# A change to a kernel

A Trainium2 kernel in raw Bass. Each change is traced through the code before it is run; then its result is given, and at the end why.

## The inputs

From the reference program:

~~~python
kernel_name = 'mk_gnn_preln_d4_gnn_r8_20fe96'
~~~

The reference program's inputs, by name, type and shape:

~~~text
x: float32 [6250, 128]
src: int32 [106250]
dst: int32 [106250]
L0_gnn_mlp_w1: float32 [256, 64]
L0_gnn_mlp_b1: float32 [64]
L0_gnn_mlp_w2: float32 [64, 1]
L0_gnn_mlp_b2: float32 [1]
L0_gnn_conv_w: float32 [128, 128]
L0_gnn_conv_b: float32 [128]
L1_gnn_W1: float32 [128, 256]
L1_gnn_b1: float32 [256]
L1_gnn_W2: float32 [256, 128]
L1_gnn_b2: float32 [128]
L2_gnn_Wm1: float32 [128, 256]
L2_gnn_bm1: float32 [256]
L2_gnn_Wm2: float32 [256, 128]
L2_gnn_bm2: float32 [128]
L2_gnn_Wn1: float32 [256, 256]
L2_gnn_bn1: float32 [256]
L2_gnn_Wn2: float32 [256, 128]
L2_gnn_bn2: float32 [128]
L3_gnn_W0: float32 [128, 128]
L3_gnn_b0: float32 [128]
L3_gnn_W1: float32 [128, 128]
L3_gnn_b1: float32 [128]
L3_gnn_W2: float32 [128, 128]
L3_gnn_b2: float32 [128]
~~~

## The kernel

This version passes the check below. Parts that the changes do not touch are left out, as marked.

~~~python
import concourse.bass as bass
from concourse import mybir
from contextlib import ExitStack
P = 128
N = 6250
E = 106250
D = 128
MH = 64
HID = 256
EPS = 1e-5
WIN_SHIFT = 7
NW = -(-N // P)
NB = NW
T = -(-E // P)
TC = -(-T // P)
TPAD = TC * P
STEPS = T + NW - 1
S = 4
# ... lines 19 to 30 left out
PARTS = 3
MB = 4
MC = -(-NW // MB)
STAT = ((0, 24), (24, NW))
X_PIECES = ((0, 12), (12, 24), (24, 36), (36, N // P))
# ... lines 36 to 57 left out
GROUP_OF = [next(g for g, (w0, w1) in enumerate(GROUP) if w0 <= w < w1) for w in range(DB)]
# ... lines 59 to 74 left out
for n, (w0, w1) in enumerate(SETS):
# ... lines 76 to 82 left out
DONE = [u for u, unit in enumerate(UNITS) if unit[4] in ("whole", "late")]
NUMBER = {u: k for k, u in enumerate(DONE)}
# ... lines 85 to 100 left out
for u, (q, w, c0, c1, kind) in enumerate(UNITS):
# ... lines 102 to 109 left out
for t, (u, c0, c1, n) in enumerate(SUBS):
    START.setdefault(u, t)
    END[u] = t
PIECE_LAST = {n: t for t, (u, c0, c1, n) in enumerate(SUBS) if n is not None}
# ... lines 114 to 128 left out
for k, u in enumerate(DONE):
# ... lines 130 to 161 left out
def after(eng, sem, value):
    if value > 0:
        eng.wait_ge(sem, value)
def pipeline(count, stages):
    for at in range(count + max(lag for lag, _ in stages)):
        for lag, stage in stages:
            if 0 <= at - lag < count:
                stage(at - lag)
def build(nc, a, out):
# ... lines 171 to 173 left out
    table = nc.dram_tensor("table", (NW * P, MH + D), f32, kind="Internal").ap()
# ... lines 175 to 177 left out
    edge_list = [nc.dram_tensor(n, (TPAD, P), i32, kind="Internal").ap() for n in ("src_list", "dst_list")]
# ... lines 179 to 181 left out
    with ExitStack() as ctx, ExitStack() as early:
        def sb(name, shape, dt=f32, at=ctx):
            return at.enter_context(nc.sbuf_tensor(name, shape, dt))
        def sem(name):
            return ctx.enter_context(nc.semaphore(name))
        acc = sb("acc", [P, NB, D])
        needed = sb("needed", [P, EARLIER], i32)
        scattering = sb("scattering", [P, KPAD + KPAD // 2])
        place = scattering[:, 0:KPAD].bitcast(i32)
        count16 = scattering[:, KPAD:].bitcast(f16)
        x_rows = scattering[:, 0:XR * WIDE * D].rearrange("p (r b d) -> p r b d", r=XR, b=WIDE)
        carry_of = sb("carry_of", [P, DB])
        dinv = sb("dinv", [P, 2, NB])
        ident = sb("ident", [P, P])
        stats = sb("stats", [P, MB, nc.vector.BN_STATS_DIM])
        moments = sb("moments", [P, MB, nc.vector.BN_AGGR_DIM])
        rstd = sb("rstd", [P, MB])
        group_iota = sb("group_iota", [P, WIDE * P], f16)
# ... lines 200 to 205 stand in the diff
        dst_rest = room[:, at:at + MB * MH].rearrange("p (b m) -> p b m", b=MB)
        at += MB * MH
        node_stats = room[:, at:at + NW * nc.vector.BN_STATS_DIM].rearrange("p (b c) -> p b c", b=NW)
        at += NW * nc.vector.BN_STATS_DIM
        node_moments = room[:, at:at + NW * nc.vector.BN_AGGR_DIM].rearrange("p (b c) -> p b c", b=NW)
        at += NW * nc.vector.BN_AGGR_DIM
        node_rstd = room[:, at:at + NW]
        at += NW
        shift = room[:, at:at + P]
        at += P
        upto = room[:, at:at + P // 2].bitcast(bf16)
        at += P // 2
        ones_b = room[:, at:at + P // 2].bitcast(bf16)
        at += P // 2
        corner = room[:, at:at + P]
        assert at + P <= DB * P // 2
# ... lines 222 to 234 left out
        w_mlp_cat = sb("w_mlp_cat", [P, 2 * MH], f32, early)
        b_mlp1 = sb("b_mlp1", [P, MH], f32, early)
        w_mlp2 = sb("w_mlp2", [P, MH], f32, early)
# ... lines 238 to 243 left out
        dst_mlp = sb("dst_mlp", [P, NB, PARTS, MH], bf16, early)
# ... lines 245 to 277 left out
        with ExitStack() as first:
            step_iota = sb("step_iota", [P, KPAD], f32, first)
            window_f = sb("window_f", [P, KPAD], f32, first)
            under_rows = sb("under_rows", [P, RING * S * (MH + D) - 2 * KPAD], f32, first)
# ... lines 282 to 297 left out
        with ExitStack() as turned:
            rows_0 = sb("rows_0", [P, RING, S, MH + D], f32, turned)
            onehot_b = sb("onehot_b", [P, HELD, S, P], bf16, turned)
            onehot_t = sb("onehot_t", [P, 2, S, P], bf16, turned)
            pre = sb("pre", [P, 2, S, MH], f32, turned)
            gelu = sb("gelu", [P, 2, S, MH], f32, turned)
            scaled = sb("scaled", [P, 2, S, MH], f32, turned)
# ... lines 305 to 320 left out
        rows_i = lists[:, :, :, :]
# ... lines 322 to 330 left out
        src_mlp = spot[:, REACHED:REACHED + NW * MH].rearrange("p (b m) -> p b m", b=NW)
        assert 3 * TC * P + TC * P // 2 <= REACHED and REACHED + NW * MH <= NB * D
        ps = ctx.enter_context(nc.psum_tensor("ps", [P, 4096], f32))
        BANK = 512
# ... lines 335 to 338 left out
        ps_mlp = ps[:, 4 * BANK:6 * BANK].rearrange("p (r s m) -> p r s m", r=2, m=MH)
        ps_deg = ps[:, 6 * BANK:6 * BANK + NW * (PARTS + 1)]
        ps_inv = ps[:, 4 * BANK:6 * BANK].rearrange("p (r n) -> p r n", r=2)[:, :, 0:S * DB].rearrange("p r (s c) -> p r s c", s=S)
        ps_node_t = ps[:, 0:2 * BANK].rearrange("p (r n) -> p r n", r=2)
        ps_node = ps[:, 2 * BANK:4 * BANK].rearrange("p (r b d) -> p r b d", r=2, b=MB)
# ... lines 344 to 362 left out
        GCN3C = dict(kind="last", conv=w_conv["L3_gnn_W2"], b=b_row["L3_gnn_b2"])
        LAYER = [GCN1, MESSAGE, UPDATE, GCN3A, GCN3B, GCN3C]
        pads_set = sem("pads_set")
        rows_in = sem("rows_in")
        lists_stored = sem("lists_stored")
        iotas = sem("iotas")
        prep = sem("prep")
        reached_set = sem("reached_set")
        tiles_counted = sem("tiles_counted")
        tile_of_set = sem("tile_of_set")
        steps_in = sem("steps_in")
        rows_set = sem("rows_set")
        edges_turned = sem("edges_turned")
        steps_set = sem("steps_set")
        x_in = [sem(f"x_in{k}") for k in range(2)]
        node_weights_in = sem("node_weights_in")
# ... lines 379 to 385 stand in the diff
        node_multiplied = sem("node_multiplied")
        first_parts = sem("first_parts")
        node_taken = sem("node_taken")
        src_mlp_set = sem("src_mlp_set")
        node_table_stored = sem("node_table_stored")
        conv_fed = sem("conv_fed")
        conv_scaled = sem("conv_scaled")
        conv_turned = sem("conv_turned")
        conv_turned_sb = sem("conv_turned_sb")
        conv_multiplied = sem("conv_multiplied")
        conv_taken = sem("conv_taken")
        conv_variances = sem("conv_variances")
        conv_roots = sem("conv_roots")
        conv_normed = sem("conv_normed")
        conv_first = sem("conv_first")
        conv_written = sem("conv_written")
        slotted = sem("slotted")
        cleared = sem("cleared")
        acc_set = sem("acc_set")
# ... lines 405 to 456 left out
        x_new = sem("x_new")
        merged = sem("merged")
        reduced = sem("reduced")
        neg_set = sem("neg_set")
        spare_set = sem("spare_set")
        sourced = sem("sourced")
        turned = sem("turned")
        turn_taken = sem("turn_taken")
        aux_set = sem("aux_set")
        other_set = sem("other_set")
        upped = sem("upped")
        hidden_set = sem("hidden_set")
        downed = sem("downed")
        d_taken = sem("d_taken")
        tabled = sem("tabled")
        d_var = sem("d_var")
# ... lines 473 to 479 stand in the diff
            return [(a, b) for a, b in ((c0, w), (w + 1, c1)) if a < b] if c0 <= w < c1 else [(c0, c1)]
        ZEROINGS = sum(len(zeroings(w, half)) for w in range(BLOCKS) for half in range(2)) + DB + 1
        block = ctx.enter_context(nc.Block())
        def node_blocks(i):
            return i * MB, min((i + 1) * MB, NW)
        def rows_gathered(eng, g):
            eng.wait_ge(gathered[g % RING], 16 * S * (g // RING + 1))
        def counted(g):
            return range(COLS * g // GROUPS, COLS * (g + 1) // GROUPS)
        def windows(g, engine):
            at = window_of[READ_FROM:READ_FROM + 1, bass.ds(g * S, S)]
            return nc.values_load_multi_w_load_instructions(
                at, engines=[engine], min_val=0, max_val=NW - 1,
                skip_runtime_bounds_check_because="a step's window is at most the last one, as the merge path has it")[1]
        SPARE_PIECES = {}
        for n, (u, c0, c1) in enumerate(PIECES):
# ... lines 496 to 527 left out
        def stored_parts(k):
            q, g, w0, w1, kind = place_of(k)
            return [(w0, w1 - 1, P), (w1 - 1, w1, N - (w1 - 1) * P)] if q == LAYERS - 1 and w1 == DB else [(w0, w1, P)]
        def kept_before(n):
            return 16 * sum(len(stored_parts(X_USES[m])) for m in range(n % XR, n, XR))
        @block.sync
        def _(sp):
            full = (TC - 1) * P
            rest_rows = E // P - full
            whole = N // P
            for e, name in enumerate(("src", "dst")):
                sp.dma_start(rows_i[:, e, 0:TC - 1, :],
                             a[name][0:full * P].rearrange("(c p j) -> p c j", p=P, j=P)).then_inc(rows_in, 16)
            sp.wait_ge(pads_set, 2)
            for e, name in enumerate(("src", "dst")):
                sp.dma_start(rows_i[0:rest_rows, e, TC - 1, :],
                             a[name][full * P:(full + rest_rows) * P].rearrange("(p j) -> p j", j=P)).then_inc(rows_in, 16)
# ... lines 545 to 556 stand in the diff
                sp.wait_ge(h_set, i + 1)
                sp.dma_start(to[:, :, MH:MH + D], h[:, b0:b1, :]).then_inc(node_table_stored, 16)
                sp.wait_ge(src_mlp_set, i + 1)
                sp.dma_start(to[:, :, 0:MH], src_mlp[:, b0:b1, :]).then_inc(node_table_stored, 16)
                if i == STEPS_READ:
                    sp.wait_ge(low_set, 1)
                    sp.dma_start(low_list.rearrange("(c p) j -> p c j", p=P), low_b[:, :, :]).then_inc(low_stored, 16)
            sp.wait_ge(zero_set, 2)
            for g in range(GROUPS):
                rows_gathered(sp, g)
                sp.dma_start(h_rows[g].rearrange("p (s d) -> p s d", s=S), rows_0[:, g % RING, :, MH:MH + D]).then_inc(rows_kept[g % RING], 16)
                sp.wait_ge(onehots, g + 1)
                sp.dma_start(onehot_list[g].rearrange("p (s e) -> p s e", s=S), onehot_b[:, g % HELD, :, :]).then_inc(onehot_kept[g % HELD], 16)
                w = g // 2
                if w < BLOCKS:
                    for c0, c1 in zeroings(w, g % 2):
                        sp.dma_start(adj_rows[w, :, c0 * P:c1 * P], zero16[:, 0:(c1 - c0) * P]).then_inc(zeroed, 16)
# ... lines 574 to 591 left out
            for i in range(MC):
                b0, b1 = node_blocks(i)
                sp.wait_ge(conv_taken, i + 1)
                sp.dma_start(x_list[b0 * P:b1 * P, :].rearrange("(b p) d -> p b d", p=P), x[:, b0:b1, :]).then_inc(x_stored, 16)
            for n, (u, c0, c1) in enumerate(PIECES):
# ... lines 597 to 614 left out
            sp.wait_ge(node_table_stored, 32 * MC)
            sp.wait_ge(low_stored, 16)
            sp.wait_ge(lists_stored, 32)
# ... lines 618 to 620 left out
        def _(pool):
# ... lines 622 to 631 left out
            nc.gpsimd.affine_select(out=ident[:, :], in_=ones[:, :], compare_op=ALU.is_equal, fill=0.0, base=0,
# ... lines 633 to 638 left out
            nc.gpsimd.tensor_copy(ident_b[:, :], ident[:, :]).then_inc(iotas, 1)
            nc.gpsimd.tensor_copy(window_iota_b[:, :], window_iota[:, :]).then_inc(iotas, 1)
            nc.gpsimd.affine_select(out=shift[:, :], in_=ident[:, :], compare_op=ALU.not_equal, fill=-1.0, base=1,
# ... lines 642 to 655 left out
            nc.gpsimd.tensor_copy(ident16[:, :], ident[:, :]).then_inc(zero_set, 1)
            nc.gpsimd.memset(zero16[:, :], 0.0).then_inc(zero_set, 1)
            pool.wait_ge(tile_of_set, 1)
            pool.wait_ge(lists_stored, 32)
            for e in range(2):
                for c in range(TC):
                    nc.gpsimd.indirect_dma_start(out=rows_s[:, e, c, :], out_offset=None, in_=edge_list[e][:, :],
# ... lines 663 to 678 left out
            pool.wait_ge(node_table_stored, 32 * MC)
# ... lines 680 to 704 left out
                                       ).then_inc(x_kept[n % XR], 16)
                    else:
                        pool.dma_start(to[b0 * P:b0 * P + some, :], x_rows[0:some, n % XR, b0 - w0, :]).then_inc(x_kept[n % XR], 16)
            for s in range(S):
                pool.wait_ge(scattered[s], 16 * SCATTERS)
            pool.wait_ge(x_stored, 16 * MC)
            pipeline(len(X_USES), [(0, load_x), (1, store_x)])
        @block.scalar
        def _(act):
            node_loads = [(w_mlp_cat[:, 0:MH], a["L0_gnn_mlp_w1"][0:D, :]), (w_mlp_cat[:, MH:2 * MH], a["L0_gnn_mlp_w1"][D:2 * D, :]),
                          (b_mlp1[:, :], a["L0_gnn_mlp_b1"].partition_broadcast(P)),
                          (w_mlp2[:, :], a["L0_gnn_mlp_w2"].rearrange("m o -> (m o)").partition_broadcast(P)),
                          (b_mlp2[:, :], a["L0_gnn_mlp_b2"].partition_broadcast(P))]
            for where, what in node_loads:
                act.dma_start(where, what).then_inc(node_weights_in, 16)
            loads = [(w[:, :], a[n][:, :]) for n, w in list(w_conv.items()) + list(w_up.items())]
# ... lines 721 to 745 stand in the diff
                nc.scalar.copy(onehot_t[:, g % 2], ps_onehot_t[:, g % 2]).then_inc(e_turned_sb, 1)
            def gelu_group(g):
                act.wait_ge(e_pre, g + 1)
                after(act, e_scaled, g - 1)
                nc.scalar.activation(gelu[:, g % 2], pre[:, g % 2], ACT.Gelu).then_inc(e_gelu, 1)
            def tanh_group(g):
                act.wait_ge(e_logit, g + 1)
# ... lines 753 to 759 stand in the diff
                    act.wait_ge(low_stored, 16)
                    act.wait_ge(zero_set, 2)
                if 0 <= g - CLEARING < NW:
                    nc.scalar.copy(acc[:, g - CLEARING, :], zero16[:, 0:D]).then_inc(cleared, 1)
            pipeline(GROUPS, [(1, copy_onehot), (3, tanh_group), (2, gelu_group), (0, clear_sums)])
            act.wait_ge(inverses, PARTS)
            nc.scalar.activation(dinv[:, :, :], dinv[:, :, :], ACT.Sqrt).then_inc(degree_roots, 1)
            def weigh(g):
                act.wait_ge(picked, g + 1)
                act.wait_ge(onehot_back[g % KEPT], 16 * (g // KEPT + 1))
                after(act, summed, GROUPS + g - SUMS + 1 if g >= SUMS else 0)
                for s in range(S):
                    last = nc.scalar.activation(onehot[:, g % SUMS, s, :], plain[:, g % KEPT, s, :], ACT.Copy, scale=norm[:, g % NORMS, s:s + 1])
                last.then_inc(onehots, 1)
# ... lines 774 to 779 stand in the diff
                for b in range(b0, b1):
                    last = nc.scalar.activation(node_pre[:, i % 2, b - b0, :], node_pre[:, i % 2, b - b0, :], ACT.Copy, scale=dinv[:, 0, b:b + 1])
                last.then_inc(conv_scaled, 1)
            def copy_sums(i):
                b0, b1 = node_blocks(i)
                act.wait_ge(conv_turned, i + 1)
                after(act, conv_multiplied, i - 1)
                nc.scalar.copy(node_t[:, i % 2, 0:(b1 - b0) * P], ps_node_t[:, i % 2, 0:(b1 - b0) * P]).then_inc(conv_turned_sb, 1)
            def take_roots(i):
                act.wait_ge(conv_variances, i + 1)
                nc.scalar.activation(rstd[:, :], rstd[:, :], ACT.Sqrt).then_inc(conv_roots, 1)
            def keep_norms(i):
                b0, b1 = node_blocks(i)
                act.wait_ge(conv_normed, i + 1)
                nc.scalar.activation(tab[0][:, b0:b1, 0, :], conv_norm[:, i % 2, 0:b1 - b0, :], ACT.Relu).then_inc(conv_first, 1)
            pipeline(MC, [(0, scale_sums), (3, keep_norms), (0, copy_sums), (2, take_roots)])
            roots = [0]
            def take_root():
                roots[0] += 1
                act.wait_ge(d_var, roots[0])
                nc.scalar.activation(rstd_d[:, :], rstd_d[:, :], ACT.Sqrt).then_inc(d_root, 1)
            def copy_aux(k):
# ... lines 802 to 810 left out
                if kind == "message":
                    nc.scalar.activation(to, of, ACT.Relu).then_inc(other_set, 1)
                    act.wait_ge(sourced, k - GS + 1)
                    nc.scalar.activation(acc[:, w0:w1, :], source[:, 0:w1 - w0, :], ACT.Relu).then_inc(acc_set, 1)
                else:
                    nc.scalar.copy(to, of).then_inc(other_set, 1)
            def relu_hidden(k):
# ... lines 818 to 820 left out
                for half in range(2):
                    last = nc.scalar.activation(hidden[:, half, 0:(w1 - w0) * P], ps_up[:, half, 0:(w1 - w0) * P], ACT.Relu,
                                                bias=LAYER[q]["up_b"][:, half:half + 1])
                last.then_inc(hidden_set, 1)
            def widen(t):
                if t < len(SUBS) and not BY_DVE[t]:
                    to, of = cast(act, t)
                    nc.scalar.copy(to, of).then_inc(cast_act, 1)
# ... lines 829 to 839 left out
                    if step == 2:
                        take_root()
        @block.tensor
        def _(pe):
            pe.wait_ge(iotas, 18)
            pe.wait_ge(reached_set, 1)
            for k0 in range(0, KPAD, KPAD // 2):
                for c in range(TC):
                    nc.tensor.matmul(ps_tile_halves[:, k0 // (KPAD // 2), :], ones_b, reached[:, c, k0:k0 + KPAD // 2],
                                     start=(c == 0), stop=(c == TC - 1))
            for k in range(TC):
                for c in range(TC):
                    last = nc.tensor.matmul(ps_tile_t[:, k:k + 1], reached[:, c, k * P:(k + 1) * P], ones_b[:, 0:1],
                                            start=(c == 0), stop=(c == TC - 1))
            last.then_inc(tiles_counted, 1)
            pe.wait_ge(in_sets_set, 1)
# ... lines 856 to 865 stand in the diff
                pe.wait_ge(node_turned_sb, i + 1)
                after(pe, node_taken, i - 1)
                after(pe, first_parts, i - 1)
                for b in range(b1 - b0):
                    last = nc.tensor.matmul(ps_node[:, i % 2, b, :], node_t[:, i % 2, b * P:(b + 1) * P], w_mlp_cat[:, :], start=True, stop=True)
                last.then_inc(node_multiplied, 1)
            def turn_steps(i):
                if i == STEPS_READ:
                    pe.wait_ge(rows_set, 1)
                    for e in range(2):
                        for c in range(TC):
# ... lines 877 to 883 stand in the diff
                for c in range(TC):
                    last = nc.tensor.transpose(ps_edges[:, e, c * P:(c + 1) * P], rows_n[:, e, c, :], ident[:, :])
            last.then_inc(nat_turned, 1)
            pe.wait_ge(nat_set, 1)
            ends = dst_nat[:, RUN_TILES - 1:RUN_TILES - 1 + RUN_TILES * SLOTS:RUN_TILES]
            for k in range(2):
                first, last = k * (KPAD // 2), (k + 1) * (KPAD // 2)
                off = 1 if k == 0 else 0
                if off:
                    nc.tensor.matmul(ps_changes[:, 0, 0:1], shift, dst_nat[:, 0:1], start=True, stop=True)
                nc.tensor.matmul(ps_changes[:, k, off:], shift, dst_nat[:, first + off:last], start=True, stop=False)
                nc.tensor.matmul(ps_changes[:, k, off:], corner, dst_nat[:, first + off - 1:last - 1], start=False, stop=True)
            nc.tensor.matmul(ps_carry_b, ident[:, P - 1:P].to_broadcast([P, P]), ends, start=True, stop=True)
            nc.tensor.matmul(ps_carry_p[0:SLOTS, :], ends, ident[:, P - 1:P], start=True, stop=True).then_inc(nat_changes, 1)
            pe.wait_ge(changed_set, 1)
            pe.wait_ge(zero_set, 2)
# ... lines 900 to 908 left out
            pe.wait_ge(first_parts, MC)
            pe.wait_ge(node_taken, MC)
            batches = [0]
            def spread_keys(g):
                while batches[0] * KEY_BATCH < min(COLS, COLS * (g + 2) // GROUPS):
# ... lines 914 to 916 left out
                    for i in range(KEY_BATCH):
                        t = b * KEY_BATCH + i
                        last = nc.tensor.transpose(ps_key[b % KEY_RING][:, i, :], key[:, t:t + 1].to_broadcast([P, P]), ident[:, :])
# ... lines 920 to 927 left out
            def dst_half(g):
# ... lines 929 to 931 left out
                for s in range(S):
                    for part in range(PARTS):
                        last = nc.tensor.matmul(ps_mlp[:, g % 2, s, :], onehot_t[:, g % 2, s, :],
                                                dst_mlp[:, bass.ds(window[s], 1), part, :].rearrange("p o m -> p (o m)"),
                                                start=(part == 0), stop=(part == PARTS - 1))
                last.then_inc(e_dst, 1)
            def add_no_degrees(begin):
                nc.tensor.matmul(ps_deg, zero16[:, 0:P].bitcast(bf16), zero16[:, 0:NW * (PARTS + 1)].bitcast(bf16),
# ... lines 940 to 944 left out
                    last = nc.tensor.matmul(ps_deg[:, bass.ds(window[s] * (PARTS + 1), PARTS + 1)], onehot_b[:, g % HELD, s, :],
                                            weight_parts[:, g % 2, s, :], start=False, stop=False)
                last.then_inc(summed, 1)
            def spread_inverses(g):
                pe.wait_ge(low_turned, g + 1)
                after(pe, picked, g - 1)
                for s in range(S):
                    for part in range(PARTS):
                        last = nc.tensor.matmul(ps_inv[:, g % 2, s, :], low_t[:, g % 2, s, :], inv_parts[:, part, :],
                                                start=part == 0, stop=part == PARTS - 1)
                last.then_inc(spread, 1)
            def sum_rows(g):
                pe.wait_ge(onehots, GROUPS + g + 1)
                after(pe, added, (g - SUMS + 1) * S)
                pe.wait_ge(rows_back[g % RING], 16 * (g // RING + 1))
                for s in range(S):
# ... lines 961 to 967 stand in the diff
            pipeline(GROUPS, [(4, sum_degrees), (1, dst_half), (0, spread_keys), (0, turn_onehots)])
            add_no_degrees(False)
# ... lines 970 to 975 stand in the diff
                after(pe, conv_turned_sb, i - 1)
                for b in range(b1 - b0):
                    last = nc.tensor.transpose(ps_node_t[:, i % 2, b * P:(b + 1) * P], node_pre[:, i % 2, b, :], ident[:, :])
                last.then_inc(conv_turned, 1)
            def multiply_sums(i):
                b0, b1 = node_blocks(i)
                pe.wait_ge(conv_turned_sb, i + 1)
                after(pe, conv_taken, i - 1)
                for b in range(b1 - b0):
                    nc.tensor.matmul(ps_node[:, i % 2, b, :], ident[:, :], b_row["L0_gnn_conv_b"][:, :], start=True, stop=False)
                    last = nc.tensor.matmul(ps_node[:, i % 2, b, :], node_t[:, i % 2, b * P:(b + 1) * P], w_conv["L0_gnn_conv_w"][:, :],
                                            start=False, stop=True)
                last.then_inc(conv_multiplied, 1)
            pipeline(MC, [(0, turn_sums), (1, multiply_sums)])
            seen = [0]
            def add_sources(t):
# ... lines 992 to 1036 left out
            def turn_sum(k):
# ... lines 1038 to 1040 left out
                for b in range(w1 - w0):
                    last = nc.tensor.transpose(ps_turn[:, b, :], source_t[:, b * P:(b + 1) * P], ident[:, :])
                last.then_inc(turned, 1)
            def set_aux(k):
# ... lines 1045 to 1050 left out
                for w in range(w0, w1):
                    of = {"gcn1": dinv[:, 1, w:w + 1].to_broadcast([P, P]), "message": source[:, w - w0, :], "update": acc[:, w, :]}[kind]
                    last = nc.tensor.transpose(ps_aux[:, w - w0, :], of, ident[:, :])
# ... lines 1054 to 1106 left out
        def _(dve):
# ... lines 1108 to 1112 left out
            nc.vector.memset(rows_i[:, 0, TC - 1, :], 0).then_inc(pads_set, 1)
            nc.vector.memset(rows_i[:, 1, TC - 1, :], FAR).then_inc(pads_set, 1)
# ... lines 1115 to 1119 left out
            dve.wait_ge(rows_in, 16 * 6)
            link(nc.vector.tensor_scalar(last_window_i[:, :], rows_i[:, 1, :, P - 1], WIN_SHIFT, None, ALU.arith_shift_right))
            link(nc.vector.tensor_copy(last_window[:, :], last_window_i[:, :]))
            dve.wait_ge(iotas, 18)
            link(nc.vector.scalar_tensor_tensor(last_step[:, :], last_window[:, :], float(NW - 1), tile_iota[:, :],
                                                ALU.min, ALU.add))
            for c in range(TC):
                last = nc.vector.tensor_scalar(reached[:, c, :], step_iota[:, :], last_step[:, c:c + 1], None, ALU.is_gt)
            last.then_inc(reached_set, 1)
            for n in range(EARLIER):
                last = nc.vector.tensor_scalar(in_sets[:, n, :], last_window[:, :], float(SETS[n][1]), None, ALU.is_lt)
            link(last)
            nc.vector.tensor_reduce(in_sets_p[:, :], in_sets[:, :, :], AX.X, ALU.add).then_inc(in_sets_set, 1)
            def node_stats_of(n):
                for b in range(*STAT[n]):
                    last = nc.vector.bn_stats(node_stats[:, b, :], x[:, b, :])
                link(last)
                for b in range(*STAT[n]):
                    last = nc.vector.bn_aggr(node_moments[:, b, :], node_stats[:, b, :])
                link(last)
                b0, b1 = STAT[n]
                nc.vector.tensor_scalar(node_rstd[:, b0:b1], node_moments[:, b0:b1, 1], EPS, None, ALU.add).then_inc(variances, 1)
            def invert_roots(n):
# ... lines 1143 to 1155 stand in the diff
            dve.wait_ge(needed_counted, 1)
            link(nc.vector.tensor_copy(needed[:, :], ps_needed))
            link(nc.vector.tensor_scalar(needed[:, :], needed[:, :], BATCH_SHIFT, None, ALU.arith_shift_right))
# ... lines 1159 to 1172 stand in the diff
                nc.vector.tensor_tensor(src_mlp[:, b0:b1, :], ps_node[:, i % 2, 0:b1 - b0, 0:MH],
                                        b_mlp1[:, :].unsqueeze(1).to_broadcast([P, b1 - b0, MH]), ALU.add).then_inc(src_mlp_set, 1)
            def split_nodes(i):
                b0, b1 = node_blocks(i)
                rest = dst_rest[:, 0:b1 - b0, :]
                dve.wait_ge(first_parts, i + 1)
                nc.vector.tensor_tensor(rest, ps_node[:, i % 2, 0:b1 - b0, MH:2 * MH], dst_mlp[:, b0:b1, 0, :], ALU.subtract).then_inc(node_taken, 1)
                dve.wait_ge(node_taken, i + 1)
                link(nc.vector.tensor_copy(dst_mlp[:, b0:b1, 1, :], rest))
                link(nc.vector.tensor_tensor(dst_mlp[:, b0:b1, 2, :], rest, dst_mlp[:, b0:b1, 1, :], ALU.subtract))
            def read_steps(i):
                if i == STEPS_READ:
                    dve.wait_ge(steps_in, 16 * 2 * TC)
                    link(nc.vector.tensor_scalar(low_i[:, :, :], rows_s[:, 0, :, :], P - 1, None, ALU.bitwise_and))
                    nc.vector.tensor_copy(low_b[:, :, :], low_i[:, :, :]).then_inc(low_set, 1)
                    nc.vector.tensor_copy(rows_f, rows_s).then_inc(rows_set, 1)
            def take_steps(i):
                if i == STEPS_READ:
                    dve.wait_ge(edges_turned, 1)
                    link(nc.vector.tensor_copy(src_of[:, :], ps_edges[:, 0, :]))
# ... lines 1193 to 1199 stand in the diff
            link(nc.vector.tensor_scalar(half_b2[:, :], b_mlp2[:, :], 0.5, None, ALU.mult))
            dve.wait_ge(nat_turned, 1)
            nc.vector.tensor_copy(key[:, :], ps_edges[:, 0, :])
            nc.vector.tensor_copy(dst_nat[:, :], ps_edges[:, 1, :]).then_inc(nat_set, 1)
            dve.wait_ge(nat_changes, 1)
            nc.vector.tensor_scalar(changed[:, :].rearrange("p (h k) -> p h k", h=2), ps_changes, 0.0, None,
                                    ALU.not_equal).then_inc(changed_set, 1)
            of_runs = dst_nat[:, RUN_TILES:COLS].rearrange("p (n t) -> p n t", t=RUN_TILES)
            in_runs = carried[:, :].rearrange("p (n t) -> p n t", t=RUN_TILES)
            nc.vector.tensor_copy(carry_p[0:SLOTS, :], ps_carry_p[0:SLOTS, :])
            nc.vector.tensor_tensor(in_runs, of_runs, ps_carry_b.unsqueeze(2).to_broadcast([P, SLOTS, RUN_TILES]), ALU.is_equal)
            link(nc.vector.tensor_scalar(late[:, :], ps_carry_b, float(P * SETS[0][1]), None, ALU.is_ge))
            for n in range(1, EARLIER):
                link(nc.vector.scalar_tensor_tensor(late[:, :], ps_carry_b, float(P * SETS[n][1]), late[:, :], ALU.is_ge, ALU.add))
            link(nc.vector.scalar_tensor_tensor(spare_row[:, :, :], late[:, :].unsqueeze(2).to_broadcast([P, SLOTS, RUN_TILES]), float(P),
                                                spare_row[:, :, :], ALU.mult, ALU.add))
            link(nc.vector.tensor_tensor(spare_row[:, :, :], spare_row[:, :, :], of_runs, ALU.subtract))
            link(nc.vector.tensor_tensor(spare_row[:, :, :], spare_row[:, :, :], in_runs, ALU.mult))
# ... lines 1218 to 1240 left out
            nc.vector.scalar_tensor_tensor(by_half, ps_runs, float(1 << ROW_BITS), by_half, ALU.mult, ALU.add).then_inc(keys_set, 1)
            due = [0]
            def compare():
# ... lines 1244 to 1250 left out
                nc.vector.scalar_tensor_tensor(same[r % 2][:, 0:1, :], ps_key[t // KEY_BATCH % KEY_RING][:, t % KEY_BATCH:t % KEY_BATCH + 1, :], key[:, t:t + 1],
                                               first_weight[:, CROSS - 1:CROSS, :], ALU.is_equal, ALU.mult,
# ... lines 1253 to 1259 left out
            def dedupe(b):
                of, at = count[:, b % 2], place[:, b * BATCH:(b + 1) * BATCH]
                dve.wait_ge(compared, BATCH * (b + 1))
                nc.vector.tensor_scalar(keep[:, :], of, float(NOT_FIRST), -1.0, ALU.is_lt, ALU.mult)
                nc.vector.scalar_tensor_tensor(dumped[:, :], of, float(NOT_FIRST), dump_f[:, :], ALU.is_ge, ALU.mult)
# ... lines 1265 to 1277 left out
            def add_halves(g):
# ... lines 1279 to 1281 left out
                nc.vector.tensor_tensor(pre[:, g % 2], ps_mlp[:, g % 2, 0:S, :], rows_0[:, g % RING, :, 0:MH], ALU.add).then_inc(e_pre, 1)
            def reduce_logits(g):
                dve.wait_ge(e_gelu, g + 1)
                nc.vector.tensor_tensor(scaled[:, g % 2], gelu[:, g % 2], w_mlp2[:, :].unsqueeze(1).to_broadcast([P, S, MH]),
                                        ALU.mult).then_inc(e_scaled, 1)
# ... lines 1287 to 1289 left out
            def write_weights(g):
                dve.wait_ge(e_tanh, g + 1)
                now, left, split = new_weight[:, g % 2], rest[:, g % 2], weight_parts[:, g % 2]
                nc.vector.tensor_scalar(now, tanh_half[:, g % 2], 0.5, 0.5, ALU.mult, ALU.add).then_inc(splitting, 1)
# ... lines 1294 to 1300 left out
                nc.vector.tensor_tensor(left, now, split[:, :, 0], ALU.subtract).then_inc(splitting, 1)
# ... lines 1302 to 1306 left out
                nc.vector.tensor_tensor(split[:, :, 2], left, split[:, :, 1], ALU.subtract).then_inc(e_weight, 1)
            pipeline(GROUPS, [(4, write_weights), (3, reduce_logits), (2, add_halves), (0, write_onehots)])
            dedupe(COLS // BATCH - 1)
            dve.wait_ge(degrees_set, 2)
            link(nc.vector.tensor_copy(deg[:, 0:NW, :], ps_deg.rearrange("p (w c) -> p w c", w=NW)))
# ... lines 1312 to 1320 left out
            nc.vector.tensor_tensor(dinv[:, :, :], dinv[:, :, :], deg_ok[:, :, :], ALU.mult).then_inc(inverses, 1)
            dve.wait_ge(inverses, PARTS + 2)
            link(nc.vector.tensor_copy(inv_parts[:, 0, :], dinv[:, 0, 0:DB]))
            link(nc.vector.tensor_tensor(inv_left[:, :], dinv[:, 0, 0:DB], inv_parts[:, 0, :], ALU.subtract))
            link(nc.vector.tensor_copy(inv_parts[:, 1, :], inv_left[:, :]))
            nc.vector.tensor_tensor(inv_parts[:, 2, :], inv_left[:, :], inv_parts[:, 1, :], ALU.subtract).then_inc(inverses, 1)
            nc.vector.tensor_scalar(carry_of[0:SLOTS, :], chunk_iota[0:SLOTS, 0, :], -float(P), carry_p[0:SLOTS, 0:1], ALU.mult, ALU.add)
            link(nc.vector.tensor_tensor(h[:, 0:NW, :], h[:, 0:NW, :], dinv[:, 0, 0:NW].unsqueeze(2).to_broadcast([P, NW, D]), ALU.mult))
# ... lines 1329 to 1333 left out
            def pick(g):
                j = g % 2
                dve.wait_ge(spread, g + 1)
                for s in range(S):
                    k = g * S + s
                    last = nc.vector.scalar_tensor_tensor(inv_all[:, s, :], chunk_iota[:, 0, :], chunk_of[:, k:k + 1],
                                                          ps_inv[:, j, s, :], ALU.is_equal, ALU.mult,
# ... lines 1341 to 1344 left out
                nc.vector.tensor_tensor(norm[:, g % NORMS, :], inv_src[:, j, :], weight[:, g * S:(g + 1) * S], ALU.mult).then_inc(picked, 1)
# ... lines 1346 to 1351 left out
            dve.wait_ge(cleared, NW)
# ... lines 1353 to 1361 left out
            def add_sums(i):
                b0, b1 = node_blocks(i)
                after(dve, conv_turned, i - 1)
                nc.vector.tensor_tensor(node_pre[:, i % 2, 0:b1 - b0, :], acc[:, b0:b1, :], h[:, b0:b1, :], ALU.add).then_inc(conv_fed, 1)
            def add_result(i):
                b0, b1 = node_blocks(i)
                dve.wait_ge(conv_multiplied, i + 1)
                nc.vector.tensor_tensor(x[:, b0:b1, :], x[:, b0:b1, :], ps_node[:, i % 2, 0:b1 - b0, :], ALU.add).then_inc(conv_taken, 1)
# ... lines 1370 to 1377 left out
            def norm_result(i):
                b0, b1 = node_blocks(i)
                dve.wait_ge(conv_roots, i + 1)
                link(nc.vector.reciprocal(rstd[:, :], rstd[:, :]))
                link(nc.vector.tensor_tensor(rstd[:, 0:b1 - b0], rstd[:, 0:b1 - b0], dinv[:, 1, b0:b1], ALU.mult))
                for b in range(b0, b1):
                    last = nc.vector.tensor_scalar(conv_norm[:, i % 2, b - b0, :], x[:, b, :], moments[:, b - b0, 0:1], rstd[:, b - b0:b - b0 + 1],
                                                   ALU.subtract, ALU.mult)
                last.then_inc(conv_normed, 1)
                dve.wait_ge(conv_normed, i + 1)
            def split_result(i):
                b0, b1 = node_blocks(i)
                dve.wait_ge(conv_first, i + 1)
                nc.vector.scalar_tensor_tensor(tab[0][:, b0:b1, 1, :], conv_norm[:, i % 2, 0:b1 - b0, :], 0.0, tab[0][:, b0:b1, 0, :],
                                               ALU.max, ALU.subtract).then_inc(conv_written, 1)
            pipeline(MC, [(4, split_result), (0, add_sums), (3, norm_result), (2, add_result)])
            dve.wait_ge(conv_written, MC)
# ... lines 1395 to 1397 left out
            nc.vector.tensor_scalar(neg_ident[:, :], ident[:, :], -1.0, None, ALU.mult).then_inc(neg_set, 1)
# ... lines 1399 to 1406 left out
            def normalize(at, into, many):
# ... lines 1408 to 1410 left out
                for b in range(many):
                    last = nc.vector.tensor_scalar(into[:, b, :], at[:, b, :], moments_d[:, b, 0:1], rstd_d[:, b:b + 1], ALU.subtract, ALU.mult)
# ... lines 1413 to 1417 left out
            def split(table, hi, lo, signal):
                link(nc.vector.tensor_copy(hi, table))
                nc.vector.tensor_tensor(lo, table, hi, ALU.subtract).then_inc(signal, 1)
# ... lines 1421 to 1452 left out
            def take_sums(k):
# ... lines 1454 to 1459 left out
                if kind == "gcn1":
                    dve.wait_ge(other_set, k + 1)
                    nc.vector.tensor_tensor(to, of, other_t[:, 0:n], ALU.mult).then_inc(reduced, 1)
# ... lines 1463 to 1470 left out
            def take_turned(k):
# ... lines 1472 to 1476 left out
                nc.vector.tensor_tensor(at, ps_turn[:, 0:many, :], inverses_of(w0, w1), ALU.mult).then_inc(turn_taken, 1)
# ... lines 1478 to 1486 left out
            def take_down(k, step):
# ... lines 1488 to 1502 left out
                if kind == "gcn1" and step == 0:
                    taken(nc.vector.tensor_tensor(at, of, inv, ALU.mult))
# ... lines 1505 to 1514 left out
                elif kind == "update" and step == 2:
                    normalize(x_at(k), work, many).then_inc(x_new, 1)
                    dve.wait_ge(x_new, k - 2 * GS + 1)
                    link(nc.vector.scalar_tensor_tensor(at, at, 0.0, inv, ALU.max, ALU.mult))
                elif kind == "gcn3" and step == 0:
                    taken(nc.vector.tensor_tensor(at, of, inv, ALU.mult))
                    link(nc.vector.tensor_tensor(at, at, LAYER[q]["b"][:, :].unsqueeze(1).to_broadcast([P, many, D]), ALU.add))
                    link(nc.vector.scalar_tensor_tensor(at, at, 0.0, inv, ALU.max, ALU.mult))
                elif kind == "last":
                    x_now = x_at(k)
                    taken(nc.vector.tensor_tensor(at, of, inv, ALU.mult))
                    link(nc.vector.tensor_tensor(at, at, LAYER[q]["b"][:, :].unsqueeze(1).to_broadcast([P, many, D]), ALU.add))
                    nc.vector.tensor_tensor(x_now, x_now, at, ALU.add).then_inc(x_new, 1)
                else:
                    if k == 0:
                        dve.wait_ge(x_stored, 16 * MC)
# ... lines 1531 to 1578 left out
~~~

## The check

Each version is built for the chip and then run in the instruction-level simulator with its race detector on. The run must end, and the outputs must be finite and agree with the reference within bounds. A version can fail by a data race, a semaphore race, a deadlock, NaN or inf, wrong values, a read of memory that it has not written, or a refusal by the build. The simulator fills memory that was never written with NaN and refuses most reads of bytes that still belong to an earlier tile. The race detector takes semaphore waits and drains, with what follows from them, as order. Queue order serves between TensorE's matmuls and transposes, except in the row-tile case below; on another engine it does not order a compute instruction's write after an earlier compute instruction's read, whatever the distance. It also counts as data races, when nothing orders them, two engines on one PSUM bank and 32-partition quadrant, reads included; two matmuls from different row tiles of one tiling mode into one bank and quadrant; and two Pool instructions in which different Q7 cores both read or both write the same 16 partitions, the cores being counted from each operand's start partition. A wait on an engine's compute instruction covers its earlier compute instructions. Most reads of SBUF or PSUM bytes last written under another tensor's name are refused, padding included.

## Change 1, to the kernel above

~~~diff
--- before.py
+++ after.py
@@ -200,6 +200,7 @@
         spare_sum = sb("spare_sum", [P, DB, P], f16)
         room = spare_sum[:, :, :].rearrange("p c j -> p (c j)").bitcast(f32)
         node_pre = room[:, 0:2 * MB * D].rearrange("p (r b d) -> p r b d", r=2, b=MB)
+        node_shift = room[:, 0:NW]
         node_t = room[:, 2 * MB * D:4 * MB * D].rearrange("p (r n) -> p r n", r=2)
         conv_norm = room[:, 4 * MB * D:6 * MB * D].rearrange("p (r b d) -> p r b d", r=2, b=MB)
         at = 4 * MB * D
@@ -379,7 +380,7 @@
         weights_in = sem("weights_in")
         variances = sem("variances")
         roots_set = sem("roots_set")
-        node_fed = sem("node_fed")
+        node_scaled = sem("node_scaled")
         h_set = sem("h_set")
         node_turned = sem("node_turned")
         node_turned_sb = sem("node_turned_sb")
@@ -473,7 +474,8 @@
         d_root = sem("d_root")
         NODE_LOADS = 5
         LOADS = len(w_conv) + len(w_up) + len(w_down) + 1 + len(b_row) + 2 * len(b_col)
-        STEPS_READ = 8
+        STEPS_READ = 6
+        ROOTS_AT = 4
         CLEARING = 20
         def zeroings(w, half):
             c0, c1 = (0, ZERO_C) if half == 0 else (ZERO_C, DB)
@@ -545,12 +547,13 @@
                 sp.dma_start(rows_i[rest_rows:rest_rows + 1, e, TC - 1, 0:E % P],
                              a[name][(full + rest_rows) * P:E].rearrange("(p j) -> p j", p=1)).then_inc(rows_in, 16)
             for k, (b0, b1) in enumerate(X_PIECES):
+                if k == len(X_PIECES) // 2:
+                    sp.wait_ge(rows_in, 16 * 6)
+                    for e in range(2):
+                        sp.dma_start(edge_list[e].rearrange("(c p) j -> p c j", p=P), rows_i[:, e, :, :]).then_inc(lists_stored, 16)
                 sp.dma_start(x[:, b0:b1, :], a["x"][b0 * P:b1 * P, :].rearrange("(b p) d -> p b d", p=P)).then_inc(x_in[k // 2], 16)
             sp.wait_ge(pads_set, 3)
             sp.dma_start(x[0:N % P, whole, :], a["x"][whole * P:N, :]).then_inc(x_in[-1], 16)
-            sp.wait_ge(rows_in, 16 * 6)
-            for e in range(2):
-                sp.dma_start(edge_list[e].rearrange("(c p) j -> p c j", p=P), rows_i[:, e, :, :]).then_inc(lists_stored, 16)
             for i in range(MC):
                 b0, b1 = node_blocks(i)
                 to = table[b0 * P:b1 * P, :].rearrange("(b p) d -> p b d", p=P)
@@ -721,25 +724,32 @@
             loads += [(w[:, :, :], a[n].rearrange("(h p) d -> p h d", p=P)) for n, w in list(w_down.items()) + [("L2_gnn_Wn1", w_up2)]]
             loads += [(b[:, :], a[n].partition_broadcast(P)) for n, b in b_row.items()]
             loads += [(b[:, k:k + 1], a[n][k * P:(k + 1) * P].rearrange("(p o) -> p o", o=1)) for n, b in b_col.items() for k in range(2)]
+            def take_node_roots(n):
+                b0, b1 = STAT[n]
+                act.wait_ge(variances, n + 1)
+                nc.scalar.activation(node_rstd[:, b0:b1], node_rstd[:, b0:b1], ACT.Sqrt).then_inc(roots_set, 1)
+            def take_later_roots(i):
+                if i == ROOTS_AT:
+                    take_node_roots(1)
+            def norm_nodes(i):
+                b0, b1 = node_blocks(i)
+                act.wait_ge(node_scaled, 1 if b1 <= STAT[0][1] else 2)
+                for b in range(b0, b1):
+                    last = nc.scalar.activation(h[:, b, :], x[:, b, :], ACT.Relu, bias=node_shift[:, b:b + 1], scale=node_rstd[:, b:b + 1])
+                last.then_inc(h_set, 1)
+            def copy_nodes(i):
+                b0, b1 = node_blocks(i)
+                act.wait_ge(node_turned, i + 1)
+                after(act, node_multiplied, i - 1)
+                nc.scalar.copy(node_t[:, i % 2, 0:(b1 - b0) * P], ps_node_t[:, i % 2, 0:(b1 - b0) * P]).then_inc(node_turned_sb, 1)
+            def take_first_part(i):
+                b0, b1 = node_blocks(i)
+                act.wait_ge(node_multiplied, i + 1)
+                nc.scalar.copy(dst_mlp[:, b0:b1, 0, :], ps_node[:, i % 2, 0:b1 - b0, MH:2 * MH]).then_inc(first_parts, 1)
+            take_node_roots(0)
+            pipeline(MC, [(3, take_first_part), (0, take_later_roots), (0, norm_nodes), (1, copy_nodes)])
             for where, what in loads:
                 act.dma_start(where, what).then_inc(weights_in, 16)
-            for n, (b0, b1) in enumerate(STAT):
-                act.wait_ge(variances, n + 1)
-                nc.scalar.activation(node_rstd[:, b0:b1], node_rstd[:, b0:b1], ACT.Sqrt).then_inc(roots_set, 1)
-            def relu_nodes(i):
-                b0, b1 = node_blocks(i)
-                act.wait_ge(node_fed, i + 1)
-                nc.scalar.activation(h[:, b0:b1, :], node_pre[:, i % 2, 0:b1 - b0, :], ACT.Relu).then_inc(h_set, 1)
-            def copy_nodes(i):
-                b0, b1 = node_blocks(i)
-                act.wait_ge(node_turned, i + 1)
-                after(act, node_multiplied, i - 1)
-                nc.scalar.activation(node_t[:, i % 2, 0:(b1 - b0) * P], ps_node_t[:, i % 2, 0:(b1 - b0) * P], ACT.Relu).then_inc(node_turned_sb, 1)
-            def take_first_part(i):
-                b0, b1 = node_blocks(i)
-                act.wait_ge(src_mlp_set, i + 1)
-                nc.scalar.copy(dst_mlp[:, b0:b1, 0, :], ps_node[:, i % 2, 0:b1 - b0, MH:2 * MH]).then_inc(first_parts, 1)
-            pipeline(MC, [(2, take_first_part), (0, relu_nodes), (0, copy_nodes)])
             def copy_onehot(g):
                 act.wait_ge(e_turned, g + 1)
                 after(act, e_dst, g - 1)
@@ -753,7 +763,6 @@
                 after(act, e_weight, g - 1)
                 nc.scalar.activation(tanh_half[:, g % 2], logit[:, g % 2], ACT.Tanh, bias=half_b2[:, 0:1],
                                      scale=0.5).then_inc(e_tanh, 1)
-            act.wait_ge(weights_in, 16 * LOADS)
             act.wait_ge(steps_set, 1)
             def clear_sums(g):
                 if g == CLEARING:
@@ -774,6 +783,7 @@
             act.wait_ge(inverses, PARTS + 3)
             for g in range(GROUPS):
                 weigh(g)
+            act.wait_ge(weights_in, 16 * LOADS)
             def scale_sums(i):
                 b0, b1 = node_blocks(i)
                 act.wait_ge(conv_fed, i + 1)
@@ -856,10 +866,10 @@
             nc.tensor.matmul(ps_needed, ones[:, :], in_sets_p[:, :], start=True, stop=True).then_inc(needed_counted, 1)
             def turn_nodes(i):
                 b0, b1 = node_blocks(i)
-                pe.wait_ge(node_fed, i + 1)
+                pe.wait_ge(h_set, i + 1)
                 after(pe, node_turned_sb, i - 1)
                 for b in range(b1 - b0):
-                    last = nc.tensor.transpose(ps_node_t[:, i % 2, b * P:(b + 1) * P], node_pre[:, i % 2, b, :], ident[:, :])
+                    last = nc.tensor.transpose(ps_node_t[:, i % 2, b * P:(b + 1) * P], h[:, b0 + b, :], ident[:, :])
                 last.then_inc(node_turned, 1)
             def multiply_nodes(i):
                 b0, b1 = node_blocks(i)
@@ -877,7 +887,7 @@
                             last = nc.tensor.transpose(ps_edges[:, e, c * P:(c + 1) * P], rows_f[:, e, c, :], ident[:, :])
                     last.then_inc(edges_turned, 1)
             pe.wait_ge(node_weights_in, 16 * NODE_LOADS)
-            pipeline(MC, [(0, turn_nodes), (1, multiply_nodes), (1, turn_steps)])
+            pipeline(MC, [(0, turn_nodes), (1, multiply_nodes), (2, turn_steps)])
             pe.wait_ge(rows_set, 2)
             pe.wait_ge(steps_set, 1)
             for e in range(2):
@@ -961,7 +971,6 @@
                     last = nc.tensor.matmul(products[:, g % SUMS, s, :], onehot[:, g % SUMS, s, :], rows[:, g % RING, s, :],
                                             start=True, stop=True)
                 last.then_inc(summed, 1)
-            pe.wait_ge(weights_in, 16 * LOADS)
             pe.wait_ge(zero_set, 2)
             add_no_degrees(True)
             pe.wait_ge(degrees_set, 1)
@@ -970,6 +979,7 @@
             pe.wait_ge(inverses, PARTS + 3)
             pipeline(GROUPS, [(0, spread_inverses), (2, sum_rows)])
             pe.wait_ge(added, GROUPS * S)
+            pe.wait_ge(weights_in, 16 * LOADS)
             def turn_sums(i):
                 b0, b1 = node_blocks(i)
                 pe.wait_ge(conv_scaled, i + 1)
@@ -1143,13 +1153,15 @@
                 b0, b1 = STAT[n]
                 dve.wait_ge(roots_set, n + 1)
                 link(nc.vector.reciprocal(node_rstd[:, b0:b1], node_rstd[:, b0:b1]))
+                nc.vector.scalar_tensor_tensor(node_shift[:, b0:b1], node_moments[:, b0:b1, 0], -1.0, node_rstd[:, b0:b1], ALU.mult, ALU.mult
+                                               ).then_inc(node_scaled, 1)
             dve.wait_ge(x_in[0], 32)
             node_stats_of(0)
             dve.wait_ge(tiles_counted, 1)
             nc.vector.tensor_copy(tile_of[:, :], ps_tile_t).then_inc(tile_of_set, 1)
+            invert_roots(0)
             dve.wait_ge(x_in[1], 48)
             node_stats_of(1)
-            invert_roots(0)
             link(nc.vector.tensor_tensor(window_f[:, :].rearrange("p (h k) -> p h k", h=2),
                                          step_iota[:, :].rearrange("p (h k) -> p h k", h=2), ps_tile_halves, ALU.subtract))
             nc.vector.tensor_copy(window_of[:, :], window_f[:, :])
@@ -1159,14 +1171,6 @@
             link(nc.vector.tensor_scalar(needed[:, :], needed[:, :], float(16 * RUN_TILES), float(16 * RUN_TILES), ALU.mult, ALU.add))
             nc.vector.tensor_scalar(needed[:, :], needed[:, :], 16 * SCATTERS, None, ALU.min).then_inc(needed_set, 1)
             invert_roots(1)
-            def norm_nodes(i):
-                b0, b1 = node_blocks(i)
-                after(dve, node_turned, i - 1)
-                after(dve, h_set, i - 1)
-                for b in range(b0, b1):
-                    last = nc.vector.tensor_scalar(node_pre[:, i % 2, b - b0, :], x[:, b, :], node_moments[:, b, 0:1], node_rstd[:, b:b + 1],
-                                                   ALU.subtract, ALU.mult)
-                last.then_inc(node_fed, 1)
             def take_src(i):
                 b0, b1 = node_blocks(i)
                 dve.wait_ge(node_multiplied, i + 1)
@@ -1193,7 +1197,7 @@
                     nc.vector.scalar_tensor_tensor(local_dst[:, :], window_f[:, :], -float(P), ps_edges[:, 1, :],
                                                    ALU.mult, ALU.add).then_inc(steps_set, 1)
             dve.wait_ge(node_weights_in, 16 * NODE_LOADS)
-            pipeline(MC, [(2, take_src), (0, norm_nodes), (0, read_steps), (2, split_nodes), (3, take_steps)])
+            pipeline(MC, [(0, take_src), (0, read_steps), (0, split_nodes), (3, take_steps)])
             nc.vector.tensor_copy(rows_n, rows_i).then_inc(rows_set, 1)
             link(nc.vector.tensor_scalar(place_n[:, :], src_of[:, :], WIN_SHIFT, None, ALU.arith_shift_right))
             nc.vector.tensor_copy(chunk_of[:, :], place_n[:, :])
~~~

### Trace

1. The diff in order:
- `node_shift = room[:, 0:NW]` is a new view over the start of `node_pre`.
- Semaphore `node_fed` becomes `node_scaled`.
- `STEPS_READ` goes 8→6 and `ROOTS_AT = 4` is new.
- SP stores `edge_list` before the second half of the x pieces.
- ACT takes roots in two places, writes `h` from `x` with scale and bias, copies `node_t`, and `take_first_part` waits on `node_multiplied` at lag 3. The weight loads are issued later.
- The `weights_in` waits on ACT and PE move down.
- PE transposes `h` after `h_set`. `turn_steps` goes to lag 2.
- DVE writes `node_shift`, runs `invert_roots(0)` earlier, drops `norm_nodes`, and runs `take_src` and `split_nodes` at lag 0.

2. SP. Six `rows_in` DMAs are issued before the x loop: two main, two rest and two tail. At k = 2, `sp.wait_ge(rows_in, 16 * 6)` asks for 96, all of them already issued. `pads_set` 2 was waited on before the rest rows. `x_in[0]` still gets 32 and `x_in[1]` 48. `lists_stored` still reaches 32. This closes.

3. `node_shift`. The writer is the `scalar_tensor_tensor` in `invert_roots`, with `node_moments[:, b0:b1, 0]`, -1.0 and `node_rstd`. The reciprocal before it is linked. The operands are fp32 in SBUF and VectorE takes them. STAT halves are 0:24 and 24:49. Blocks 0 to 5 end at 24 and wait for `node_scaled` 1; blocks 6 to 12 wait for 2. Values: x·rstd − mean·rstd, then Relu, equals the old form up to rounding. The later writer of the same bytes, `node_pre` in `add_sums`, comes after the edge phase. The bytes have a writer before each printed read.

4. Can the roots deadlock? NW = 49, MC = 13. DVE: stats 0, `invert_roots(0)` waits `roots_set` 1, which ACT gives before its pipeline. DVE then gives `variances` 2, waits `needed_counted`, and waits `roots_set` 2. ACT gives the second root at its trip 4, after `take_first_part(0)` at trip 3 and `take_first_part(1)` at trip 4. Those need `node_multiplied` 1 and 2. PE's `multiply_nodes(0)` and `(1)` have `after` values −1 and 0, so no wait. `copy_nodes(2)` at ACT trip 3 needs `node_turned` 3, and PE gives it before it stops in `multiply_nodes(2)` on `node_taken` 1. ACT therefore reaches the root, and DVE goes on. No cycle.

5. Steps reading. DVE trip 6: `take_src(6)` waits `node_multiplied` 7, made at PE trip 7, before `turn_steps(6)` at PE trip 8 waits `rows_set` 1. `multiply_nodes(7)` at PE trip 8 needs `node_taken` 6, from DVE trip 5. `take_steps` at DVE trip 9 needs `edges_turned`, given at PE trip 8. `take_src(12)` needs `node_multiplied` 13 and PE reaches it. The pipeline runs through.

6. PSUM before the nodes. DVE now reads `ps_tile_halves` and `ps_needed` after `node_scaled` 1, so PE's transposes may run beside these reads. Formerly `node_fed` stood after them. The banks of `ps_tile_halves` and `ps_needed` are left out, so this is not decided here.

7. `ps_node` readers. `ps_node = ps[:, 2 * BANK:4 * BANK]` with r=2, so slot i % 2 is a whole bank, 2 or 3. ACT: `act.wait_ge(node_multiplied, i + 1)`, then a copy from `ps_node[:, i % 2, 0:b1 - b0, MH:2 * MH]`. DVE: `dve.wait_ge(node_multiplied, i + 1)`, then `tensor_tensor(src_mlp..., ps_node[:, i % 2, 0:b1 - b0, 0:MH], ...)`. The removed ACT wait was `src_mlp_set, i + 1`, which put ACT's read after DVE's. Does anything else order the two reads?

8. By trips. i = 0 and 1: DVE's `take_src` stands after the wait on `roots_set` 2, which ACT increments after first parts 0 and 1, and a wait on an engine's compute instruction covers its earlier compute instructions. Ordered.
i = 2: ACT trip 5 waits `node_multiplied` 3 and reads bank 2. DVE trip 2 waits `node_multiplied` 3 and reads bank 2. Before it, DVE has waited `first_parts` 2 in `split_nodes(1)`, which reaches no further than part 1. ACT's last news of DVE is `variances` 2, plus what follows from `node_multiplied` 3: `node_taken` 1. Neither covers the other's read number 2.
i = 3: the same in bank 3. i = 6: ACT has `node_scaled` 2, signalled before all `take_src`, so no help there either. i = 12: the same in bank 2.
`split_nodes(i)` waits `first_parts` i+1, but it follows `take_src(i)` and orders only its own read and what DVE does later.

9. Do disjoint columns save it? Columns 0:64 against 64:128 of each 128 are in one bank and all four quadrants. The Trainium skill's PSUM page says two engines on one bank and quadrant collide, reads against reads included, whichever bytes are touched. The check counts it too. Both reads are released by the same increment, so they overlap in practice.

10. The other moved waits. PE's reads of `h` and the stores of `h` precede the later DVE scaling of `h` through `node_table_stored` and the edge phase. PE waits `weights_in` before `b_row` and `w_conv` in `multiply_sums`. The half-bias uses `b_mlp2`, covered by `node_weights_in`. These close.

11. Weighing: no deadlock or bad value shows in the printed code. From block 2 on, ACT and DVE read the same `ps_node` bank with no order, on every schedule. The forecast is a data race in the form of a PSUM bank conflict.

Verdict before the run: it fails with a data race (chance of passing: 4 in 100).

### Result

The version failed with a data race.

~~~text
PsumBankConflict: PSUM bank conflict (core 0): DVE READ(ps) and the earlier Activation READ(ps) both use PSUM bank 2, partitions 0-31, and nothing orders them: the earlier instruction is Activation instruction #34 and engine DVE is only synchronized with Activation instructions through #28.
Prior Instruction I-11725 : ACT TensorCopy wait:S[node_multiplied]>=3 out=[dt.bfloat16@dst_mlp_set+1536:[[9408, 128], [192, 4], [1, 64]]] in=[dt.float32@ps_set+1088:[[4096, 128], [128, 4], [1, 64]]]  update:S[first_parts]++1
Current Instruction I-69236 : DVE TensorTensor wait:S[node_multiplied]>=3 out=[dt.float32@acc_set+3648:[[6272, 128], [1, 256]]] in=[dt.float32@ps_set+1024:[[4096, 128], [128, 4], [1, 64]], dt.float32@b_mlp1_set:[[64, 128], [0, 4], [1, 64]]] op=AluOpType.add  update:S[src_mlp_set]++1
~~~

## Trying a fix

Steps 7 and 8 of the trace found this fault: Activation #34 is `take_first_part(2)`, and DVE, synchronized through #28, is in `take_src(2)`. Restoring ACT's `src_mlp_set` wait would block root 2, which `invert_roots(1)` needs first; DVE must wait for `first_parts` instead.

~~~diff
--- before.py
+++ after.py
@@ -1175,4 +1175,5 @@
                 b0, b1 = node_blocks(i)
                 dve.wait_ge(node_multiplied, i + 1)
+                dve.wait_ge(first_parts, i + 1)
                 nc.vector.tensor_tensor(src_mlp[:, b0:b1, :], ps_node[:, i % 2, 0:b1 - b0, 0:MH],
                                         b_mlp1[:, :].unsqueeze(1).to_broadcast([P, b1 - b0, MH]), ALU.add).then_inc(src_mlp_set, 1)
~~~

`take_src(i)` now reads after ACT's copy of the same bank. `split_nodes(i)` already needed that count in the same trip, so only `read_steps(6)` gains a dependence: `first_parts` 7 needs `node_multiplied` 7 from PE trip 7, before `turn_steps(6)` waits at trip 8. No cycle results. Slot reuse stays guarded by `node_taken` and `first_parts`. The remaining risk is a later fault hidden by this one, in left-out lines or the moved weight loads. Chance of passing: 87 in 100.

The patched version passed the check.

The pass confirms that ordering ACT's read before `take_src`'s cures the race; the patched version was not run on a chip. The bank's two reads lose their overlap, and the rest of the change stays. "DVE must wait" is too strong: ACT could wait, were root 2 taken before part 0. "only `read_steps(6)` gains a dependence" is false: `take_src(i)`, and SP's store behind `src_mlp_set`, gain one too.

## Why change 1 failed

The Trainium skill's PSUM page gives the deciding rule: two engines on one bank and quadrant at the same time collide, reads against reads included, even at disjoint columns. Before the change, `act.wait_ge(src_mlp_set, i + 1)` kept the two reads apart. The page measured error 1004 and wrong data for overlapping ScalarE and VectorE reads, so a chip is exposed whenever the two overlap in time.

The trace in hindsight. The forecast was right, by the real cause; steps 7 and 8 decided it, and both hold. Step 8 cites `first_parts` 2 as DVE's news of ACT; the later tie is `roots_set` 2, which still ends before part 2. Step 9's "they overlap in practice" is a guess about timing that no run shows. Step 6 left the banks of `ps_tile_halves` and `ps_needed` open; the patched version keeps those accesses, so the check accepts them. Its pass likewise supports steps 2, 3, 4, 5 and 10.

To carry over. When a wait on another reader's signal is replaced by a wait on the shared producer, check whether the two readers are different engines on one PSUM bank and quadrant; disjoint columns and read-only access do not excuse the lost order. Follow the first slots and a later one separately, since a start-up wait can order only the first.
